# A change to a kernel

A Trainium2 kernel in raw Bass. Each change is traced through the code before it is run; then its result is given, and at the end why.

## The inputs

From the reference program:

~~~python
kernel_name = 'mk_perceiver_d1_seqx_r4_c825d0'
~~~

The reference program's inputs, by name, type and shape:

~~~text
x: float32 [32, 32, 1024]
ctx_4096: float32 [32, 257, 1024]
L0_xattn_Wq: float32 [1024, 1024]
L0_xattn_Wk: float32 [1024, 256]
L0_xattn_Wv: float32 [1024, 256]
L0_xattn_Wo: float32 [1024, 1024]
L0_attn_eta: float32 [1]
L0_ffn_gate_w: float32 [1024, 8]
L0_ffn_expert_w: float32 [8, 1024, 1024]
~~~

## The kernel

This version passes the check below. Parts that the changes do not touch are left out, as marked.

~~~python
from contextlib import ExitStack
import concourse.bass as bass
from concourse import mybir
ALU = mybir.AluOpType
ACT = mybir.ActivationFunctionType
AXX = mybir.AxisListType.X
F32 = mybir.dt.float32
F32R = mybir.dt.float32r
U32 = mybir.dt.uint32
I32 = mybir.dt.int32
P = 128
B = 32
SQ = 32
SK = 257
D = 1024
KC = D // P
NH, NG, DH = 32, 8, 32
REP = NH // NG
KV = NG * DH
NT = B * SQ // P
BT = P // SQ
SCALE = DH ** -0.5
EPS = 1e-5
E = 8
SKP = SK + 1
PASSES = ((0, 0), (0, 1), (1, 0))
SLOT = KC * D
SLOT_BYTES = 4 * SLOT
HIGH0, HIGH1, LOW0, LOW1, STAGE = (i * SLOT_BYTES for i in range(5))
class Shared:
    def __init__(self, nc, ctx):
        sb = lambda *a: ctx.enter_context(nc.sbuf_tensor(*a))
        sem = lambda n: ctx.enter_context(nc.semaphore(n))
        self.ident = sb("ident", [P, P], F32)
        base = nc.sbuf_base
        sb("shared_map", [P, 4 * SLOT + 4 * D], F32)
        self.at = lambda name, offset, shape, dtype=F32: nc.alloc_sbuf_tensor_at(name, shape, dtype, offset=base + offset)
        self.wkv = [self.at("wkv_" + part, HIGH1 + i * SLOT_BYTES // 2, [P, KC, 2 * KV], F32R) for i, part in enumerate("hl")]
        self.cx = self.at("cx", STAGE, [P, 2, 2, D])
        self.oT = self.at("oT", HIGH0, [P, KC, B * SQ])
        self.wo = [self.at("wo_h", HIGH1, [P, KC, D], F32R), self.at("wo_l", LOW1, [P, KC, D], F32R)]
        self.w = [self.at("w_h", HIGH0, [P, 2 * SLOT], F32R), self.at("w_l", LOW0, [P, 2 * SLOT], F32R)]
        self.y_pos = sb("y_pos", [P, 2 * NT], I32)
        self.wts = sb("wts", [P, 2 * NT], F32)
        self.tiles = sb("tiles", [1, 5, COLS], I32)
        self.banks = [ctx.enter_context(nc.psum_tensor(f"bank{i}", [P, 512], F32)) for i in range(8)]
        self.chunk_loaded = [sem(f"chunk_loaded{c}") for c in range(KC)]
# ... lines 48 to 53 stand in the diff
    for t in range(head):
        step(t, t % 2)
    with eng.Fori(0, pairs) as i:
        step(2 * i + head, head % 2)
        step(2 * i + head + 1, (head + 1) % 2)
    for t in range(head + 2 * pairs, n):
        step(t, t % 2)
def wait_apart(eng, sem, value, passed):
    eng.wait_ge(sem, value)
    if not known(value):
        eng.sem_inc(passed, 1)
def known(t):
    return isinstance(t, int)
class Norm:
    def __init__(self, nc, ctx, name):
        self.stats = ctx.enter_context(nc.sbuf_tensor(name + "_stats", [P, 2, 6], F32))
        self.mean_var = ctx.enter_context(nc.sbuf_tensor(name + "_mean_var", [P, 2], F32))
        self.rstd = ctx.enter_context(nc.sbuf_tensor(name + "_rstd", [P, 1], F32))
        self.var_eps = ctx.enter_context(nc.sbuf_tensor(name + "_var_eps", [P, 1], F32))
        self.minus_half = ctx.enter_context(nc.sbuf_tensor(name + "_minus_half", [P, 1], F32))
        self.eps_added = ctx.enter_context(nc.semaphore(name + "_eps_added"))
        self.passed = ctx.enter_context(nc.semaphore(name + "_passed"))
        self.stats_ready = ctx.enter_context(nc.semaphore(name + "_stats_ready"))
        self.var_ready = ctx.enter_context(nc.semaphore(name + "_var_ready"))
        self.rstd_ready = ctx.enter_context(nc.semaphore(name + "_rstd_ready"))
    def on_vector(self, dve, t, out, src):
        for h in range(2):
            dve.bn_stats(self.stats[:, h, :], src[:, h * 512:(h + 1) * 512]).then_inc(self.stats_ready, 1)
        wait_apart(dve, self.stats_ready, 2 * t + 2, self.passed)
        dve.bn_aggr(self.mean_var[:, :], self.stats[:, :, :].rearrange("p a b -> p (a b)")).then_inc(self.var_ready, 1)
        dve.wait_ge(self.rstd_ready, t + 1)
        return dve.tensor_scalar(out, src, self.mean_var[:, 0:1], self.rstd[:, 0:1], ALU.subtract, ALU.mult)
    def start_gpsimd(self, pool):
        pool.memset(self.minus_half[:, :], -0.5).then_inc(self.eps_added, 1)
        pool.wait_ge(self.eps_added, 1)
    def on_gpsimd(self, pool, t):
        wait_apart(pool, self.var_ready, t + 1, self.passed)
# ... lines 91 to 93 left out
def queries(nc, sh, x, wq, wk, wv, context, q_dram, cl):
    with ExitStack() as ctx:
        sb = lambda *a: ctx.enter_context(nc.sbuf_tensor(*a))
        sem = lambda n: ctx.enter_context(nc.semaphore(n))
        ident, banks, wkv, cx, chunk_loaded, cx_loaded = sh.ident, sh.banks, sh.wkv, sh.cx, sh.chunk_loaded, sh.cx_loaded
        wkv_raw = sh.at("wkv_raw", STAGE, [P, KC, 2 * KV])
        wq_raw = sh.at("wq_raw", HIGH0, [P, KC, D])
        wq_s = [sh.at("wq_h", LOW0, [P, KC, D], F32R), sh.at("wq_l", LOW1, [P, KC, D], F32R)]
# ... lines 102 to 122 left out
        def _(sp):
            def load_x(t, par):
                sp.dma_start(x_in[:, par, :], x[bass.ts(t, P), :]).then_inc(x_loaded[par], 16)
# ... lines 126 to 137 left out
            sp.dma_start(cl[:, :], context[:, 2 * P, :]).then_inc(sh.cl_loaded, 16)
# ... lines 139 to 152 left out
        def _(act):
# ... lines 154 to 180 left out
            def store_q(t, par):
                act.wait_ge(qT_l_ready, t + 1)
                for part in range(2):
                    act.dma_start(q_dram[part, bass.ds(t, 1)].rearrange("a p n -> p (a n)"),
# ... lines 185 to 199 left out
        def _(dve):
# ... lines 201 to 205 left out
            def xT_low(t, par):
                for h in range(2):
                    dve.wait_ge(xT_h_ready, 2 * t + h + 1)
                    dve.tensor_tensor(xT[1][:, par, h * 512:(h + 1) * 512], xT_ps[h][:, :],
                                      xT[0][:, par, h * 512:(h + 1) * 512].bitcast(F32), ALU.subtract).then_inc(xT_l_ready, 1)
            def qT_low(t, par):
# ... lines 212 to 214 left out
                for h in range(2):
                    for m in range(4):
                        o = dve.scalar_tensor_tensor(out=by_batch(qT[1][:, par, :])[:, 4 * h + m],
                                                     in0=qT_ps[h][:, m * P:(m + 1) * P].rearrange("p (b q) -> p b q", q=SQ),
                                                     scalar=SCALE, in1=by_batch(qT[0][:, par, :])[:, 4 * h + m].bitcast(F32),
                                                     op0=ALU.mult, op1=ALU.subtract)
# ... lines 221 to 224 left out
            for c in range(KC):
                dve.wait_ge(wq_h_ready, c + 1)
                dve.tensor_tensor(wq_s[1][:, c, :], wq_raw[:, c, :], wq_s[0][:, c, :].bitcast(F32), ALU.subtract).then_inc(wq_ready, 1)
            def step(t, par):
# ... lines 229 to 232 left out
                if known(t) and t == 0:
                    dve.wait_ge(wkv_h_ready, KC)
                    for c in range(KC):
                        dve.tensor_tensor(wkv[1][:, c, :], wkv_raw[:, c, :], wkv[0][:, c, :].bitcast(F32),
                                          ALU.subtract).then_inc(wkv_l_ready, 1)
# ... lines 238 to 283 left out
def context_rows(context, b):
    return context[bass.ds(b, 1), 0:2 * P, :].rearrange("o (p a) n -> p (o a n)", a=2)
# ... lines 286 to 305 left out
def cross_attention(nc, sh, context, wo, q_dram, k_dram, vlast_dram, cl):
    with ExitStack() as ctx:
        sb = lambda *a: ctx.enter_context(nc.sbuf_tensor(*a))
        sem = lambda n: ctx.enter_context(nc.semaphore(n))
        ident, banks, wkv, cx, oT, wo_s, chunk_loaded, cx_loaded = (
            sh.ident, sh.banks, sh.wkv, sh.cx, sh.oT, sh.wo, sh.chunk_loaded, sh.cx_loaded)
        half = SLOT_BYTES // 2
        cT = [sh.at("cT_" + part, LOW0 + i * half, [P, 2, KC, 2 * P], F32R) for i, part in enumerate("hl")]
        kT = [sh.at("kT_" + part, LOW1 + i * half, [P, 2, 2, SKP], F32R) for i, part in enumerate("hl")]
        clT = [sh.at("clT_" + part, LOW1 + i * half + 16 * SKP, [P, KC, P], F32R) for i, part in enumerate("hl")]
        zeros = sh.at("zeros", LOW1 + 16 * SKP + 4 * KC * P, [P, 512])
        vl_sb = sh.at("vl_sb", LOW1 + half + 16 * SKP + 4 * KC * P, [B, KV])
        assert 16 * SKP + 4 * KC * P + 4 * 512 <= half
        wo_raw = [sh.at("wo_raw0", STAGE, [P, KC // 2, D]), sh.at("wo_raw1", LOW0, [P, KC // 2, D])]
# ... lines 320 to 349 left out
        passed = sem("passed1")
# ... lines 351 to 361 left out
        def _(sp):
# ... lines 363 to 368 left out
            def step(b, par):
# ... lines 370 to 381 left out
                for part, ready in enumerate((kT_h_ready, kT_l_ready)):
                    if part == 0:
                        wait_apart(sp, klast_ready, 2 * b + 2, passed)
# ... lines 385 to 399 left out
        def _(pool):
# ... lines 401 to 406 left out
            def q_of_batch(b, part):
                return q_dram[part, bass.ds(b // BT, 1), :, bass.ds((b % BT) * NG * SQ, NG * SQ)].rearrange("o (g d) n -> d (o g) n", g=4)
            def step(b, par):
                st = Stages(b)
                if st.project:
# ... lines 412 to 414 left out
                    for part in range(2):
                        pool.tensor_copy(kT[part][:, par, :, SK - 1:SK], kl[part][:, :, bass.ds(b, 1)].bitcast(F32)).then_inc(klast_ready, 1)
                if st.heads:
                    if not known(b) or b >= 3:
                        pool.wait_ge(o_done, b - 2)
                    pool.dma_start(vl[:, 1 - par, :], vlast_dram[bass.ds(b - 1, 1)].rearrange("o s n -> s (o n)")).then_inc(vl_loaded[1 - par], 16)
# ... lines 421 to 429 left out
        def _(act):
# ... lines 431 to 452 left out
            def step(b, par):
                st = Stages(b)
                for s in range(NG):
                    if st.heads:
                        act.wait_ge(max_done, NG * (b - 1) + s + 1)
                        act.activation(prob[:, 1 - par, s, 0:SK], s_ps[s % 2][:, 0:SK], ACT.Exp, bias=nmax[:, 1 - par, s:s + 1],
# ... lines 459 to 470 left out
                    if s == 5 and st.rest:
                        act.wait_ge(o_turned, b - 1)
                        act.activation(oT[:, :, bass.ds((b - 2) * SQ, SQ)],
# ... lines 474 to 482 left out
        def _(dve):
            def context_low(b, par, m):
                dve.wait_ge(cT_h_ready, 4 * b + m + 1)
                high = cT[0][:, par, 2 * m:2 * m + 2, :].rearrange("p a n -> p (a n)").bitcast(F32)
                dve.tensor_tensor(cT[1][:, par, 2 * m:2 * m + 2, :].rearrange("p a n -> p (a n)"), cT_ps[m % 2][:, :],
                                  high, ALU.subtract).then_inc(cT_l_ready, 1)
            dve.wait_ge(clT_h_ready, 1)
            dve.tensor_tensor(clT[1][:, :, 0:B], cT_ps[0][:, 0:KC * B].rearrange("p (k b) -> p k b", b=B),
                              clT[0][:, :, 0:B].bitcast(F32), ALU.subtract).then_inc(clT_l_ready, 1)
            dve.wait_ge(kl_h_ready, 1)
            dve.tensor_tensor(kl[1][:, :, :].rearrange("p j b -> p (j b)"), k_ps[:, 0:2 * B],
                              kl[0][:, :, :].rearrange("p j b -> p (j b)").bitcast(F32), ALU.subtract).then_inc(kl_l_ready, 1)
            for m in range(4):
                context_low(0, 0, m)
            def step(b, par):
                st = Stages(b)
                for s in range(NG):
# ... lines 500 to 505 left out
                    if s == 3 and st.project:
# ... lines 507 to 509 left out
                        dve.tensor_tensor(kT[1][:, par, :, 0:2 * P], k_ps[:, :].rearrange("p (j n) -> p j n", j=2),
                                          kT[0][:, par, :, 0:2 * P].bitcast(F32), ALU.subtract).then_inc(kT_l_ready, 1)
# ... lines 512 to 522 left out
                    for c in wo_chunks(b, s):
# ... lines 524 to 527 left out
                        dve.tensor_tensor(wo_s[1][:, c, :], wo_loaded(c), wo_s[0][:, c, :].bitcast(F32), ALU.subtract).then_inc(wo_l_ready, 1)
            over_batches(dve, step)
        @block.tensor
        def _(pe):
# ... lines 532 to 584 left out
            pe.wait_ge(sh.cl_loaded, 16)
# ... lines 586 to 655 left out
ROWS = (E - 1) * B * SQ + (COLS - E + 1) * P
def mixing(nc, sh, x, eta, gate, expert_w, x3_dram, n_dram, slot_dram):
    with ExitStack() as ctx:
        sb = lambda *a: ctx.enter_context(nc.sbuf_tensor(*a))
        sem = lambda n: ctx.enter_context(nc.semaphore(n))
        ident, banks, oT, wo_s, chunk_loaded = sh.ident, sh.banks, sh.oT, sh.wo, sh.chunk_loaded
        w_h_ready, w_l_ready, y_pos, wts, tiles = sh.w_h_ready, sh.w_l_ready, sh.y_pos, sh.wts, sh.tiles
        raw = sh.at("expert0_raw", HIGH1, [P, KC, D])
        expert0 = [sh.w[part][:, 0:SLOT].rearrange("p (c n) -> p c n", n=D) for part in range(2)]
        ot = [sb("ot_h", [P, 2, KC, P], F32R), sb("ot_l", [P, 2, KC, P], F32R)]
        x_in, x2 = sh.at("x_in2", STAGE, [P, 2, D]), sh.at("x2", STAGE + 8 * D, [P, 2, D])
# ... lines 667 to 678 left out
        scale = sb("scale", [P, 2, 1], F32)
# ... lines 680 to 683 left out
        gap = sb("gap", [P, 1], F32)
        egap = sb("egap", [P, 1], F32)
# ... lines 686 to 688 left out
        before = sb("before", [P, E], F32)
        ranked = sb("ranked", [P, E], F32)
        row = sb("row", [P, 2, E], F32)
        slot = sb("slot", [P, 2 * NT], I32)
# ... lines 693 to 696 left out
        token = sb("token", [P, NT], I32)
        zero_slots = sb("zero_slots", [P, ROWS // P], I32)
# ... lines 699 to 703 left out
        first = sb("first", [P, E], F32)
        zero8 = sb("zero8", [P, E], F32)
        cut = sb("cut", [P, E], F32)
        slot_f = sb("slot_f", [P, 2 * NT], F32)
        behind = sb("behind", [P, 2 * NT, E], F32)
        cuts = sb("cuts", [P, 2 * NT, E], F32)
        cut_of = sb("cut_of", [P, 2 * NT], F32)
        tile_iota = sb("tile_iota", [1, COLS], F32)
        reached = sb("reached", [1, COLS, E], F32)
        start = sb("start", [1, COLS, E], F32)
        e_f = sb("e_f", [1, 2, COLS], F32)
        f_f = sb("f_f", [1, 2, COLS], F32)
        norm2 = Norm(nc, ctx, "norm2")
        norm3 = Norm(nc, ctx, "norm3")
        o_ps, t_ps, r_ps, g_ps, e_ps = banks[0:2], banks[2:4], banks[4:6], banks[6], banks[7]
        x_loaded = [sem("x2_loaded0"), sem("x2_loaded1")]
        small_loaded, slots_zeroed = sem("small_loaded"), sem("slots_zeroed")
        consts = sem("consts")
        ot_h_ready, ot_l_ready, xo_done, x2_ready, y_ready = sem("ot_h_ready"), sem("ot_l_ready"), sem("xo_done"), sem("x2_ready"), sem("y_ready")
        t_done, t_copied, g_done, blocks, low_ready, prob_ready, probT_ready = (
            sem("t_done"), sem("t_copied"), sem("g_done"), sem("blocks"), sem("low_ready"), sem("prob_ready"), sem("probT_ready"))
        psr_ready, scale_ready, r_done, z_ready, x3_ready, n_ready = (
            sem("psr_ready"), sem("scale_ready"), sem("r_done"), sem("z_ready"), sem("x3_ready"), sem("n_ready"))
        x3_stored = [sem("x3_stored0"), sem("x3_stored1")]
        gate_done, logits_ready, route, gap_ready, egap_ready, both_ready, rank_done, rows_ready = (
            sem("gate_done"), sem("logits_ready"), sem("route"), sem("gap_ready"), sem("egap_ready"), sem("both_ready"),
            sem("rank_done"), sem("rows_ready"))
        scattered, counted, plan, passed = sem("scattered"), sem("counted"), sem("plan"), sem("passed2")
        N_STEPS = NT + 3
        def steps(eng, step):
            pipelined(eng, N_STEPS, step, head=3, tail=4)
        def on(t, lag):
# ... lines 736 to 742 stand in the diff
            return 2 * t - 3
        @block.sync
        def _(sp):
            def load_x(t, par):
                sp.dma_start(x_in[:, par, :], x[bass.ts(t, P), :]).then_inc(x_loaded[par], 16)
            load_x(0, 0)
            load_x(1, 1)
            sp.dma_start(gate_sb[:, :, :], gate.rearrange("(c p) e -> p c e", p=P)).then_inc(small_loaded, 16)
            sp.dma_start(eta_sb[:, :], eta.rearrange("(a b) -> a b", a=1).to_broadcast([P, 1])).then_inc(small_loaded, 16)
            sp.wait_ge(consts, 10)
            sp.dma_start(slot_dram.rearrange("(p n) o -> p (n o)", p=P), zero_slots[:, :]).then_inc(slots_zeroed, 16)
            def step(t, par):
                if (not known(t) or t >= 1) and (not known(t) or t + 1 < NT) and not (known(t) and t < 1):
                    sp.wait_ge(x2_ready, 2 * t)
                    load_x(t + 1, 1 - par)
                if known(t) and t == NT:
                    sp.wait_ge(xo_done, 2 * NT)
                    for c in range(KC):
                        sp.dma_start(raw[:, c, :], expert_w[0, c * P:(c + 1) * P, :]).then_inc(chunk_loaded[c], 16)
                if on(t, 2):
                    sp.wait_ge(n_ready, t - 1)
                    sp.dma_start(n_dram[bass.ds((t - 2) * P, P), :], n[:, par, :]).then_inc(x3_stored[par], 16)
                    sp.dma_start(x3_dram[bass.ds((t - 2) * P, P), :], x3[:, par, :]).then_inc(x3_stored[par], 16)
            steps(sp, step)
            for par in range(2):
                sp.wait_ge(x3_stored[par], 32 * NT // 2)
        @block.gpsimd
        def _(pool):
            pool.memset(probT[:, :], 0.0).then_inc(consts, 1)
            pool.memset(ones[:, :], 1.0).then_inc(consts, 1)
            pool.memset(before[:, :], 0.0).then_inc(consts, 1)
            pool.memset(zero_slots[:, :], 0).then_inc(consts, 1)
            pool.memset(zero8[:, :], 0.0).then_inc(consts, 1)
            pool.iota(expert_iota[:, :], [[1, E]], base=0, channel_multiplier=0, allow_small_or_imprecise_dtypes=True).then_inc(consts, 1)
            pool.iota(region[:, :], [[B * SQ, E]], base=0, channel_multiplier=0, allow_small_or_imprecise_dtypes=True).then_inc(consts, 1)
            pool.iota(token[:, :], [[P, NT]], base=0, channel_multiplier=1).then_inc(consts, 1)
            pool.iota(steps128[:, :, :], [[0, E], [P, NT]], base=0, channel_multiplier=0, allow_small_or_imprecise_dtypes=True).then_inc(consts, 1)
            pool.iota(tile_iota[:, :], [[1, COLS]], base=0, channel_multiplier=0, allow_small_or_imprecise_dtypes=True).then_inc(consts, 1)
            pool.wait_ge(consts, 10)
            pool.affine_select(out=earlier[:, :], in_=ones[:, :], compare_op=ALU.is_gt, fill=0.0, base=0,
                               pattern=[[1, P]], channel_multiplier=-1).then_inc(consts, 1)
            norm2.start_gpsimd(pool)
            norm3.start_gpsimd(pool)
            pool.wait_ge(slots_zeroed, 16)
            def step(t, par):
                if on(t, 1):
                    norm2.on_gpsimd(pool, t - 1)
                if on(t, 2):
                    for h in range(2):
                        pool.wait_ge(z_ready, 2 * (t - 2) + h + 1)
                        if h == 0 and (not known(t) or t >= 4):
                            pool.wait_ge(x3_stored[par], (t - 2 - par) * 16)
                        pool.tensor_tensor(x3[:, par, h * 512:(h + 1) * 512], x2[:, par, h * 512:(h + 1) * 512],
                                           x3z[:, par, h * 512:(h + 1) * 512], ALU.add).then_inc(x3_ready, 1)
                    norm3.on_gpsimd(pool, t - 2)
                if on(t, 3):
                    wait_apart(pool, rows_ready, t - 2, passed)
                    for c in range(2):
                        pool.indirect_dma_start(slot_dram, bass.IndirectOffsetOnAxis(ap=slot_of(t - 3, c), axis=0),
                                                token_of(t - 3), None).then_inc(scattered, 16)
            def slot_of(t, c):
                return slot[:, bass.ds(2 * t + c, 1)]
            def token_of(t):
                return token[:, bass.ds(t, 1)]
# ... lines 807 to 812 stand in the diff
                if not known(t) or t >= 2:
                    act.wait_ge(xo_done, 2 * t - 2)
                act.activation(ot[0][:, par, :, :], oT[:, :, bass.ds(t * P, P)], ACT.Copy).then_inc(ot_h_ready, 1)
            ot_high(0, 0)
            def copy_turned(dst, number):
                for h in range(2):
                    act.wait_ge(t_done, 2 * number + h + 1)
                    act.activation(dst[:, h * 512:(h + 1) * 512], t_ps[h][:, :], ACT.Copy).then_inc(t_copied, 1)
            def step(t, par):
                if on(t, -1) and on(t, 0):
                    ot_high(t + 1, 1 - par)
                if on(t, 1):
                    if not known(t) or t >= 2:
                        act.wait_ge(g_done, t - 1)
                    copy_turned(yT, turned_before(t))
                if on(t, 2):
# ... lines 829 to 841 stand in the diff
            steps(act, step)
        @block.vector
        def _(dve):
            def ot_low(t, par):
                dve.wait_ge(ot_h_ready, t + 1)
                dve.tensor_tensor(ot[1][:, par, :, :], oT[:, :, bass.ds(t * P, P)], ot[0][:, par, :, :].bitcast(F32), ALU.subtract).then_inc(ot_l_ready, 1)
            ot_low(0, 0)
            dve.wait_ge(consts, 11)
            dve.wait_ge(small_loaded, 32)
            def step(t, par):
                if on(t, 1):
                    dve.wait_ge(x_loaded[1 - par], (t - 2 + par) * 8 + 16)
                    if not known(t) or t >= 3:
                        dve.wait_ge(x3_ready, 2 * (t - 3) + 2)
                    for h in range(2):
                        dve.wait_ge(xo_done, 2 * (t - 1) + h + 1)
# ... lines 858 to 865 stand in the diff
                    for h in range(2):
# ... lines 867 to 876 stand in the diff
                        q = slice(b * SQ, (b + 1) * SQ)
                        dve.tensor_copy(scores[q, :], g_ps[q, q]).then_inc(blocks, 1)
                    dve.wait_ge(blocks, 4 * t)
                    dve.tensor_reduce(low[:, :], scores[:, :], AXX, ALU.min).then_inc(low_ready, 1)
                    dve.wait_ge(prob_ready, t)
                    dve.reciprocal(scale[:, 1 - par, :], psum_row[:, :]).then_inc(psr_ready, 1)
                    if not known(t) or t >= 2:
                        dve.wait_ge(r_done, 2 * (t - 1))
                    for b in range(BT):
                        q = slice(b * SQ, (b + 1) * SQ)
                        o = dve.transpose(probT[q, q], prob[q, :])
# ... lines 888 to 898 stand in the diff
            def route_tile(t):
                c = 12 * t
                dve.wait_ge(gate_done, t + 1)
                chain(dve.tensor_copy(logits[:, :], e_ps[:, 0:E]), c + 1)
                chain(dve.max(top[:, :], logits[:, :]), c + 2)
                dve.tensor_tensor(gap[:, :], top[:, 1:2], top[:, 0:1], ALU.subtract).then_inc(gap_ready, 1)
                chain(dve.max_index(top_i[:, :], top[:, :], logits[:, :]), c + 3)
                chain(dve.tensor_copy(chosen_f[:, :], top_i[:, 0:2]), c + 4)
                for k in range(2):
                    chain(dve.tensor_scalar(hot[:, k, :], expert_iota[:, :], chosen_f[:, k:k + 1], None, ALU.is_equal), c + 5 + k)
                dve.tensor_tensor(both[:, :], hot[:, 0, :], hot[:, 1, :], ALU.add).then_inc(both_ready, 1)
            def rank_tile(t):
                c = 12 * t
                dve.wait_ge(egap_ready, t + 1)
                chain(dve.tensor_scalar(chosen_f[:, 0:1], egap[:, :], 1.0, None, ALU.add), c + 7)
                chain(dve.reciprocal(wts[:, bass.ds(2 * t, 1)], chosen_f[:, 0:1]), c + 8)
                dve.tensor_tensor(wts[:, bass.ds(2 * t + 1, 1)], egap[:, :], wts[:, bass.ds(2 * t, 1)], ALU.mult)
                dve.wait_ge(rank_done, t + 1)
                chain(dve.tensor_tensor(ranked[:, :], e_ps[:, 64:64 + E], region[:, :], ALU.add), c + 9)
                dve.tensor_tensor(before[:, :], before[:, :], both[:, :], ALU.add)
                chain(dve.tensor_tensor(row[:, :, :], hot[:, :, :], ranked[:, :].unsqueeze(1).to_broadcast([P, 2, E]), ALU.mult), c + 10)
                chain(dve.tensor_reduce(slot_f[:, bass.ds(2 * t, 2)], row[:, :, :], AXX, ALU.add), c + 11)
                chain(dve.tensor_copy(slot[:, bass.ds(2 * t, 2)], slot_f[:, bass.ds(2 * t, 2)]), c + 12)
                dve.sem_inc(rows_ready, 1)
            steps(dve, step)
            pc = [0]
            def then(o):
                pc[0] += 1
                o.then_inc(plan, 1)
                dve.wait_ge(plan, pc[0])
            dve.wait_ge(counted, 1)
            then(dve.tensor_copy(counts[:, :], e_ps[:, 0:E]))
            then(dve.tensor_tensor(over[:, :, :], counts[:, :].unsqueeze(2).to_broadcast([P, E, NT]), steps128[:, :, :], ALU.is_gt))
# ... lines 932 to 937 left out
            then(dve.tensor_tensor(first[:, :], first[:, :], n_tiles1[:, :], ALU.subtract))
# ... lines 939 to 944 left out
            then(dve.tensor_tensor(f_f[:, 1, :], tile_iota[:, :], e_f[:, 1, :], ALU.subtract))
# ... lines 946 to 949 left out
            then(dve.tensor_tensor(f_f[:, 0, :], e_f[:, 0, :], e_f[:, 1, :], ALU.mult))
            then(dve.tensor_copy(tiles[:, 2, :], f_f[:, 0, :]))
            then(dve.scalar_tensor_tensor(out=cut[:, :], in0=first[:, :], scalar=-float(P), in1=region[:, :], op0=ALU.mult, op1=ALU.add))
            then(dve.tensor_tensor(behind[:, :, :], slot_f[:, :].unsqueeze(2).to_broadcast([P, 2 * NT, E]),
                                   region[:, :].unsqueeze(1).to_broadcast([P, 2 * NT, E]), ALU.is_ge))
            then(dve.tensor_tensor(cuts[:, :, :], behind[:, :, :], cut[:, :].unsqueeze(1).to_broadcast([P, 2 * NT, E]), ALU.mult))
            then(dve.tensor_reduce(cut_of[:, :], cuts[:, :, :], AXX, ALU.max))
            then(dve.tensor_tensor(behind[:, :, 0], slot_f[:, :], cut_of[:, :], ALU.subtract))
            then(dve.tensor_copy(y_pos[:, :], behind[:, :, 0]))
        @block.tensor
        def _(pe):
            def product(t, par, unit):
                h = unit // 4
                if unit == 0:
                    pe.wait_ge(ot_l_ready, t + 1)
                if unit % 4 == 0 and (not known(t) or t >= 1):
                    pe.wait_ge(x2_ready, 2 * (t - 1) + h + 1)
                for k in range(unit % 4 * 2, unit % 4 * 2 + 2):
                    for m, (a, b) in enumerate(PASSES):
                        o = pe.matmul(o_ps[h][:, :], ot[a][:, par, k, :], wo_s[b][:, k, h * 512:(h + 1) * 512],
                                      start=(k == 0 and m == 0), stop=(k == KC - 1 and m == 2))
                if unit % 4 == 3:
                    o.then_inc(xo_done, 1)
            def turn(src, number):
                for k in range(KC):
                    if k % 4 == 0 and (not known(number) or number >= 1):
                        pe.wait_ge(t_copied, 2 * (number - 1) + k // 4 + 1)
                    o = pe.transpose(t_ps[k // 4][:, k % 4 * P:(k % 4 + 1) * P], src[:, k * P:(k + 1) * P], ident[:, :])
                    if k % 4 == 3:
                        o.then_inc(t_done, 1)
            def step(t, par):
                if known(t) and t == 1:
# ... lines 982 to 988 stand in the diff
                    if unit == 2 and on(t, 2):
                        pe.wait_ge(probT_ready, t - 1)
                        for h in range(2):
                            if not known(t) or t >= 3:
                                pe.wait_ge(z_ready, 2 * (t - 3) + h + 1)
                            pe.matmul(r_ps[h][:, :], probT[:, :], y[:, par, h * 512:(h + 1) * 512], start=True, stop=True).then_inc(r_done, 1)
                    if unit == 4 and on(t, 1):
                        pe.wait_ge(y_ready, t)
                        turn(y[:, 1 - par, :], turned_before(t))
                    if unit == 6 and on(t, 2):
                        pe.wait_ge(n_ready, t - 1)
                        turn(n[:, par, :], turned_before(t) + (1 if on(t, 1) else 0))
                    if unit == 6 and on(t, 1):
                        pe.wait_ge(t_copied, 2 * turned_before(t) + 2)
                        if not known(t) or t >= 2:
                            pe.wait_ge(blocks, 4 * (t - 1))
                        for k in range(KC):
                            o = pe.matmul(g_ps[:, 0:P], yT[:, k * P:(k + 1) * P], yT[:, k * P:(k + 1) * P], start=(k == 0), stop=(k == KC - 1))
                        o.then_inc(g_done, 1)
                    if on(t, 0):
                        product(t, par, unit)
                if on(t, 2):
                    pe.wait_ge(t_copied, 2 * (turned_before(t) + (1 if on(t, 1) else 0)) + 2)
                    if not known(t) or t >= 3:
                        pe.wait_ge(rows_ready, t - 2)
                    for k in range(KC):
                        o = pe.matmul(e_ps[:, 0:E], nT[:, k * P:(k + 1) * P], gate_sb[:, k, :], start=(k == 0), stop=(k == KC - 1))
                    o.then_inc(gate_done, 1)
            steps(pe, step)
            pe.wait_ge(rows_ready, NT)
            pe.matmul(e_ps[:, 0:E], ones[:, :], before[:, :], start=True, stop=True).then_inc(counted, 1)
def experts(nc, sh, expert_w, n_dram, slot_dram, x3_dram, y_dram, raw):
    with ExitStack() as ctx:
        sb = lambda *a: ctx.enter_context(nc.sbuf_tensor(*a))
# ... lines 1023 to 1033 stand in the diff
        def entry(eng, i, what, most):
            return eng.value_load(tiles[0:1, what, bass.ds(i, 1)], min_val=0, max_val=most)
        def steps(eng, step, unused=None):
            def step_if_used(i, par):
                if known(i) and i < E:
                    step(i, par)
                    return
                used = entry(eng, i, 3, 1)
                with eng.If(used > 0):
                    step(i, par)
                if unused:
                    with eng.If(used < 1):
                        unused(i, par)
            pipelined(eng, MT, step_if_used, head=3, tail=2)
        block = ctx.enter_context(nc.Block())
        @block.sync
# ... lines 1050 to 1055 stand in the diff
                for c in range(KC):
                    sp.wait_ge(w_l_ready, KC * e - KC + c + 1)
                    load_chunk(e, c)
            for c in range(KC):
                sp.wait_ge(w_l_ready, KC * (E - 1) + c + 1)
                sp.dma_start(raw[:, c, :], x3_dram[c * P:(c + 1) * P, :]).then_inc(sh.x3_loaded, 16)
        @block.gpsimd
        def _(pool):
            def first_row(i):
                e = entry(pool, i, 0, E - 1)
                j = entry(pool, i, 1, COLS - E)
                return pool.snap(e * (B * SQ) + j * P, min_val=0, max_val=ROWS - P)
            def load_idx(i, par):
                pool.dma_start(idx[:, par:par + 1], slot_dram[bass.ds(first_row(i), P), :]).then_inc(idx_loaded, 16)
# ... lines 1070 to 1091 stand in the diff
            pool.wait_ge(idx_loaded, used * 16 + 48)
            pool.wait_ge(y_stored, 16 * MT)
        @block.scalar
        def _(act):
            def rows_high(i, par):
                if not known(i) or i >= 2:
                    act.wait_ge(y_done, 2 * i - 2)
                for h in range(2):
                    act.wait_ge(gT_done, 2 * i + h + 1)
                    act.activation(gT[0][:, par, h * 512:(h + 1) * 512], t_ps[h][:, :], ACT.Copy).then_inc(gT_h_ready, 1)
            def split_high(e, slot):
                for c in range(KC):
                    act.wait_ge(chunk_loaded[c], 16 * e + 48)
                    act.activation(w[0][:, bass.ds(slot + c * D, D)], raw[:, c, :], ACT.Copy).then_inc(w_h_ready, 1)
            rows_high(0, 0)
            def step(i, par):
                rows_high(i + 1, 1 - par)
                flag = entry(act, i, 2, 1)
                e = entry(act, i, 0, E - 1)
                with act.If(flag > 0):
                    if not known(i) or i >= 1:
                        act.wait_ge(y_done, 2 * i)
                    split_high(e + 1, (e + 1) % 2 * SLOT)
                if not known(i) or i >= 2:
                    act.wait_ge(y_stored, 16 * i - 16)
                act.wait_ge(y_done, 2 * i + 1)
                act.activation(y_sb[:, par, 0:512], y_ps[par][0][:, :], ACT.Copy).then_inc(y0_copied, 1)
            steps(act, step)
        @block.vector
        def _(dve):
            def rows_low(i, par):
                for h in range(2):
                    dve.wait_ge(gT_h_ready, 2 * i + h + 1)
                    dve.tensor_tensor(gT[1][:, par, h * 512:(h + 1) * 512], t_ps[h][:, :],
                                      gT[0][:, par, h * 512:(h + 1) * 512].bitcast(F32), ALU.subtract).then_inc(gT_l_ready, 1)
            def split_low(e, slot):
                for c in range(KC):
                    dve.wait_ge(w_h_ready, KC * e + c + 1)
                    dve.tensor_tensor(w[1][:, bass.ds(slot + c * D, D)], raw[:, c, :],
                                      w[0][:, bass.ds(slot + c * D, D)].bitcast(F32), ALU.subtract).then_inc(w_l_ready, 1)
            rows_low(0, 0)
            def step(i, par):
# ... lines 1134 to 1138 left out
                if not known(i) or i >= 2:
                    dve.wait_ge(y_stored, 16 * i - 16)
                dve.wait_ge(y_done, 2 * i + 2)
                dve.tensor_copy(y_sb[:, par, 512:D], y_ps[par][1][:, :]).then_inc(y1_copied, 1)
            steps(dve, step)
        @block.tensor
        def _(pe):
            def turn(i, par):
                pe.wait_ge(xg_loaded, 16 * i + 16)
                for k in range(KC):
                    if k % 4 == 0 and (not known(i) or i >= 1):
                        pe.wait_ge(gT_l_ready, 2 * i - 1 + k // 4)
                    o = pe.transpose(t_ps[k // 4][:, k % 4 * P:(k % 4 + 1) * P], xg[:, par, k * P:(k + 1) * P], ident[:, :])
# ... lines 1152 to 1154 left out
            def step(i, par):
                e = entry(pe, i, 0, E - 1)
                slot = pe.snap(e % 2 * SLOT, min_val=0, max_val=SLOT)
                pe.wait_ge(w_l_ready, KC * e + KC)
# ... lines 1159 to 1162 left out
                for unit in range(KC):
                    h = unit // 4
                    if unit == 4:
                        turn(i + 1, 1 - par)
                    for k in range(unit % 4 * 2, unit % 4 * 2 + 2):
                        for n, (a, b) in enumerate(PASSES):
                            o = pe.matmul(y_ps[par][h][:, :], gT[a][:, par, k * P:(k + 1) * P],
                                          w[b][:, bass.ds(slot + (k * D + h * 512), 512)],
                                          start=(k == 0 and n == 0), stop=(k == KC - 1 and n == 2))
                    if unit % 4 == 3:
                        o.then_inc(y_done, 1)
            steps(pe, step)
def combine(nc, sh, y_dram, out, raw):
    assert KC == NT
    with ExitStack() as ctx:
        sem = lambda n: ctx.enter_context(nc.semaphore(n))
        x3, y_pos, wts = raw, sh.y_pos, sh.wts
        yy = sh.at("yy", HIGH0, [P, 2 * NT, D])
# ... lines 1181 to 1184 left out
        def _(pool):
            for t in range(NT):
                for k in range(2):
                    pool.indirect_dma_start(yy[:, 2 * t + k, :], None, y_dram, bass.IndirectOffsetOnAxis(
                        ap=y_pos[:, 2 * t + k:2 * t + k + 1], axis=0)).then_inc(y_loaded[t], 16)
        @block.vector
        def _(dve):
            dve.wait_ge(sh.x3_loaded, 16 * NT)
# ... lines 1193 to 1205 left out
def program(nc, x, context, wq, wk, wv, wo, eta, gate, expert_w, out):
    scratch = lambda name, shape, dt: nc.dram_tensor(name, shape, dt, kind="Internal").ap()
# ... lines 1208 to 1211 left out
    n_dram = scratch("n_scratch", [B * SQ, D], F32)
    slot_dram = scratch("slot_scratch", [ROWS, 1], I32)
    y_dram = scratch("y_scratch", [MT * P, D], F32)
    with ExitStack() as ctx:
        sh = Shared(nc, ctx)
        with nc.sbuf_tensor("cl", [B, D], F32) as cl:
            queries(nc, sh, x, wq, wk, wv, context, q_dram, cl)
            cross_attention(nc, sh, context, wo, q_dram, k_dram, vlast_dram, cl)
        mixing(nc, sh, x, eta, gate, expert_w, x3_dram, n_dram, slot_dram)
        with nc.sbuf_tensor("raw", [P, KC, D], F32) as raw:
            experts(nc, sh, expert_w, n_dram, slot_dram, x3_dram, y_dram, raw)
            combine(nc, sh, y_dram, out, raw)
# ... lines 1224 to 1246 left out
~~~

## The check

Each version is built for the chip and then run in the instruction-level simulator with its race detector on. The run must end, and the outputs must be finite and agree with the reference within bounds. A version can fail by a data race, a semaphore race, a deadlock, NaN or inf, wrong values, a read of memory that it has not written, or a refusal by the build. The simulator fills memory that was never written with NaN and refuses most reads of bytes that still belong to an earlier tile.

## Change 1, to the kernel above

~~~diff
--- before.py
+++ after.py
@@ -48,6 +48,9 @@
         self.cl_loaded, self.cx_loaded = sem("cl_loaded"), [sem("cx_loaded0"), sem("cx_loaded1")]
         self.w_h_ready, self.w_l_ready = sem("w_h_ready"), sem("w_l_ready")
         self.x3_loaded = sem("x3_loaded")
+        self.idx = sb("idx", [P, 2], I32)
+        self.xg = self.at("xg", STAGE, [P, 2, D])
+        self.idx_loaded, self.xg_loaded = sem("idx_loaded"), sem("xg_loaded")
 def pipelined(eng, n, step, head=1, tail=1):
     assert head % 2 == 1
     pairs = (n - head - tail) // 2
@@ -736,7 +739,7 @@
             return not known(t) or 0 <= t - lag < NT
         block = ctx.enter_context(nc.Block())
         def expert0_chunks(t):
-            return range(KC // 2 * (t - NT - 1), KC // 2 * (t - NT)) if known(t) and t > NT else ()
+            return {NT + 1: range(0, 5), NT + 2: range(5, KC)}.get(t, ()) if known(t) else ()
         def turned_before(t):
             if known(t):
                 return sum((0 <= s - 1 < NT) + (0 <= s - 2 < NT) for s in range(t))
@@ -807,6 +810,12 @@
             for t in range(N_STEPS):
                 step(t, t % 2)
             pool.wait_ge(scattered, 16 * 2 * NT)
+            pool.dma_start(sh.idx[:, 0:1], slot_dram[0:P, :]).then_inc(sh.idx_loaded, 16)
+            pool.wait_ge(x2_ready, 2 * NT)
+            for par in range(2):
+                pool.wait_ge(x3_stored[par], 32 * NT // 2)
+            pool.wait_ge(sh.idx_loaded, 16)
+            pool.indirect_dma_start(sh.xg[:, 0, :], None, n_dram, bass.IndirectOffsetOnAxis(ap=sh.idx[:, 0:1], axis=0)).then_inc(sh.xg_loaded, 16)
         @block.scalar
         def _(act):
             def ot_high(t, par):
@@ -829,13 +838,13 @@
                     if not known(t) or t >= 3:
                         act.wait_ge(gate_done, t - 2)
                     copy_turned(nT, turned_before(t) + (1 if on(t, 1) else 0))
+                if on(t, 3):
+                    act.wait_ge(gap_ready, t - 2)
+                    act.activation(egap[:, :], gap[:, :], ACT.Exp).then_inc(egap_ready, 1)
                 if on(t, 1):
                     act.wait_ge(low_ready, t)
                     act.activation(prob[:, :], scores[:, :], ACT.Exp, bias=low[:, 0:1], scale=-1.0,
                                    accum_out=psum_row[:, :]).then_inc(prob_ready, 1)
-                if on(t, 3):
-                    act.wait_ge(gap_ready, t - 2)
-                    act.activation(egap[:, :], gap[:, :], ACT.Exp).then_inc(egap_ready, 1)
                 for c in expert0_chunks(t):
                     act.wait_ge(chunk_loaded[c], 48)
                     act.activation(expert0[0][:, c, :], raw[:, c, :], ACT.Copy).then_inc(w_h_ready, 1)
@@ -858,8 +867,6 @@
                         dve.tensor_tensor(x2[:, 1 - par, h * 512:(h + 1) * 512], o_ps[h][:, :], x_in[:, 1 - par, h * 512:(h + 1) * 512], ALU.add).then_inc(x2_ready, 1)
                     dve.wait_ge(x2_ready, 2 * t)
                     norm2.on_vector(dve, t - 1, y[:, 1 - par, :], x2[:, 1 - par, :]).then_inc(y_ready, 1)
-                if on(t, 3):
-                    route_tile(t - 3)
                 if on(t, 2):
                     if not known(t) or t >= 4:
                         dve.wait_ge(x3_stored[par], (t - 2 - par) * 16)
@@ -867,10 +874,18 @@
                         dve.wait_ge(r_done, 2 * (t - 2) + h + 1)
                         dve.scalar_tensor_tensor(out=x3z[:, par, h * 512:(h + 1) * 512], in0=r_ps[h][:, :], scalar=scale[:, par, :],
                                                  in1=y[:, par, h * 512:(h + 1) * 512], op0=ALU.mult, op1=ALU.add).then_inc(z_ready, 1)
+                if on(t, 3):
+                    route_tile(t - 3)
+                if on(t, 2):
                     dve.wait_ge(x3_ready, 2 * (t - 2) + 2)
                     norm3.on_vector(dve, t - 2, n[:, par, :], x3[:, par, :]).then_inc(n_ready, 1)
                 if on(t, -1) and on(t, 0):
                     ot_low(t + 1, 1 - par)
+                for c in expert0_chunks(t):
+                    dve.wait_ge(w_h_ready, c + 1)
+                    dve.tensor_tensor(expert0[1][:, c, :], raw[:, c, :], expert0[0][:, c, :].bitcast(F32), ALU.subtract).then_inc(w_l_ready, 1)
+                if on(t, 3):
+                    rank_tile(t - 3)
                 if on(t, 1):
                     dve.wait_ge(g_done, t)
                     for b in range(BT):
@@ -888,11 +903,6 @@
                     o.then_inc(probT_ready, 1)
                     dve.wait_ge(psr_ready, t)
                     dve.tensor_scalar(scale[:, 1 - par, :], scale[:, 1 - par, :], eta_sb[:, 0:1], None, ALU.mult).then_inc(scale_ready, 1)
-                if on(t, 3):
-                    rank_tile(t - 3)
-                for c in expert0_chunks(t):
-                    dve.wait_ge(w_h_ready, c + 1)
-                    dve.tensor_tensor(expert0[1][:, c, :], raw[:, c, :], expert0[0][:, c, :].bitcast(F32), ALU.subtract).then_inc(w_l_ready, 1)
             def chain(o, count):
                 o.then_inc(route, 1)
                 wait_apart(dve, route, count, passed)
@@ -982,7 +992,7 @@
                     pe.wait_ge(consts, 11)
                     pe.wait_ge(small_loaded, 32)
                 for unit in range(KC):
-                    if unit == 5 and on(t, 3):
+                    if unit == 7 and on(t, 3):
                         pe.wait_ge(both_ready, t - 2)
                         pe.matmul(e_ps[:, 64:64 + E], earlier[:, :], both[:, :], start=True, stop=False)
                         pe.matmul(e_ps[:, 64:64 + E], ones[:, :], before[:, :], start=False, stop=True).then_inc(rank_done, 1)
@@ -1023,11 +1033,11 @@
         sem = lambda n: ctx.enter_context(nc.semaphore(n))
         ident, banks, w, tiles, chunk_loaded, w_h_ready, w_l_ready = (
             sh.ident, sh.banks, sh.w, sh.tiles, sh.chunk_loaded, sh.w_h_ready, sh.w_l_ready)
-        idx = sb("idx", [P, 2], I32)
         gT = [sb("gT_h", [P, 2, D], F32R), sb("gT_l", [P, 2, D], F32R)]
-        xg, y_sb = sh.at("xg", STAGE, [P, 2, D]), sh.at("y_sb", STAGE + 8 * D, [P, 2, D])
+        idx, xg, idx_loaded, xg_loaded = sh.idx, sh.xg, sh.idx_loaded, sh.xg_loaded
+        y_sb = sh.at("y_sb", STAGE + 8 * D, [P, 2, D])
         t_ps, y_ps = banks[0:2], [banks[2:4], banks[4:6]]
-        idx_loaded, xg_loaded, y_stored = sem("idx_loaded"), sem("xg_loaded"), sem("y_stored")
+        y_stored = sem("y_stored")
         gT_done, gT_h_ready, gT_l_ready = sem("gT_done"), sem("gT_h_ready"), sem("gT_l_ready")
         y_done, y0_copied, y1_copied = sem("y_done"), sem("y0_copied"), sem("y1_copied")
         passed = sem("passed3")
@@ -1050,6 +1060,7 @@
         def _(sp):
             def load_chunk(e, c):
                 sp.dma_start(raw[:, c, :], expert_w[bass.ds(e, 1), c * P:(c + 1) * P, :].rearrange("o p n -> p (o n)")).then_inc(chunk_loaded[c], 16)
+            sp.wait_ge(xg_loaded, 32)
             for c in range(KC):
                 load_chunk(1, c)
             with sp.Fori(2, E) as e:
@@ -1070,22 +1081,23 @@
             def gather(i, par):
                 wait_apart(pool, idx_loaded, 16 * i + 16, passed)
                 pool.indirect_dma_start(xg[:, par, :], None, n_dram, bass.IndirectOffsetOnAxis(ap=idx[:, par:par + 1], axis=0)).then_inc(xg_loaded, 16)
-            for i in range(2):
-                load_idx(i, i)
-                gather(i, i)
-                pool.wait_ge(xg_loaded, 16 * i + 16)
+            load_idx(1, 1)
+            pool.wait_ge(xg_loaded, 16)
+            gather(1, 1)
             load_idx(2, 0)
             def step(i, par):
+                if known(i) and i == 0:
+                    pool.wait_ge(xg_loaded, 32)
                 pool.wait_ge(gT_done, 2 * i + 2)
                 gather(i + 2, par)
                 pool.wait_ge(xg_loaded, 16 * i + 48)
                 load_idx(i + 3, 1 - par)
                 pool.wait_ge(y0_copied, i + 1)
                 pool.wait_ge(y1_copied, i + 1)
+                if not known(i) or i >= 1:
+                    pool.wait_ge(y_stored, 16 * i)
                 store(i, par)
             def store(i, par):
-                if not known(i) or i >= 1:
-                    pool.wait_ge(y_stored, 16 * i)
                 pool.dma_start(y_dram[bass.ds(i * P, P), :], y_sb[:, par, :]).then_inc(y_stored, 16)
             steps(pool, step, unused=store)
             used = pool.value_load(tiles[0:1, 4, 0:1], min_val=E, max_val=MT)
~~~

### Trace

1. The diff, hunk by hunk.
- Shared: `idx`, `xg` (at STAGE), `idx_loaded` and `xg_loaded` become shared.
- `expert0_chunks`: the 4+4 split becomes chunks 0..4 at t=9 and 5..7 at t=10 (NT=8).
- mixing Pool tail: loads index tile 0 and gathers `xg[:, 0]`.
- mixing ACT: `egap` moves ahead of `prob`.
- mixing DVE: `route_tile` moves behind the z operations; expert0's low part and `rank_tile` move ahead of the `g_done` block, whose last instruction writes `scale`.
- mixing PE: the rank matmuls (bank 7) move from unit 5 to unit 7.
- experts: local names go, SP waits for `xg_loaded` 32, the Pool prologue starts at tile 1, and the `y_stored` wait moves from `store` into `step`.

2. Shared names. `xg` lies on `x_in2` at STAGE. Does the early gather overwrite live x rows? The Pool waits `x2_ready` 2*NT=16, which is the last DVE read of `x_in`, so all eight tiles are consumed. `n_dram` is complete because each `x3_stored[par]` must reach 128 (two DMAs, four tiles, 16 each). `slot_dram` is complete by `scattered` 256, and `idx_loaded` 16 precedes the gather's index read. Closed.

3. Experts' Pool. `load_idx(1, 1)` brings `idx_loaded` to 32, `xg_loaded` 16 is waited, then `gather(1, 1)` waits 16*1+16=32. `load_idx(2, 0)` overwrites `idx[:, 0]` after gather 0 has landed. Step 0 waits `xg_loaded` 32, then gather 2 waits `idx_loaded` 48 and `xg_loaded` 16*0+48=48 is waited next. The counts agree. SP's wait for 32 is met by Pool work that does not need SP, so no cycle arises.

4. The moved `y_stored` wait. `unused=store` now issues without it. Can a count be filled early? ACT and DVE wait `16 * i - 16` only in used steps, and the last used step's Pool part waits `y0_copied` and `y1_copied` before any unused store. The final wait is the full 16*MT, and the stores only read `y_sb` and write distinct rows. Closed.

5. Does the new DVE order deadlock? Steps run t=0..10, with the loop over 3..6. At t=5 DVE does norm2(4), z(3) on `r_done` 7 and 8 from PE unit 2, and route(2) on `gate_done` 3, which PE gave at the end of step 4. Then come norm3(3), `ot_low(6)` and rank(2). `rank_done` 3 comes from unit 7, after unit 6 needs `n_ready` 4 and the y copies, both earlier. `egap_ready` 3 needs ACT past the nT copy, which needs unit 6's turn, again after norm3. ACT's `prob` needs `low_ready` 5, after rank on DVE, and rank does not need it. No cycle.

6. At t=9, DVE waits `w_h_ready` 1..5. ACT reaches those after nT and `egap`, fed by route(6) and norm3(7), both ahead on DVE. At t=10 chunks 5..7 follow the same path. `chunk_loaded` 48 is fed by SP after `xo_done` 16, so oT at HIGH0 is no longer read when ACT writes there. Closed.

7. Bank 7. The rank matmul with `start=True` waits `both_ready`, which follows the chained copy of `e_ps[:, 0:E]`. The gate matmul waits `rows_ready` t-2, after `ranked` has been read. No DVE access meets a PE write there.

8. The move also takes the chained waits away from between `scale`'s write and its read. The writer is `dve.tensor_scalar(scale[:, 1 - par, :], ...).then_inc(scale_ready, 1)`, now the last DVE instruction of a step. The reader is the next step's `scalar_tensor_tensor` with `scalar=scale[:, par, :]`. No printed line waits on `scale_ready`. What orders them?

9. First trip: step 1 writes `scale[:, 0]`; step 2 (par 0) reads it. Between them step 2 runs x2 and `dve.wait_ge(x2_ready, 4)`, a completion of later DVE instructions, then `stats_ready`. DVE executes in strict FIFO, so that later completion covers the earlier write. Middle trip: step 5 writes slot 0 and step 6 reads slot 0, with `x2_ready` 12 between. Covered.

10. Last trip: step 8 (par 0) writes `scale[:, 1]`. Step 9 (par 1) has `on(9, 1)` false, since 8 < 8 fails, so x2, its wait and norm2 all vanish. `on(9, 2)` is true (7). `expert0_chunks(8)` is empty, and rank(5) now precedes the scale write. The DVE stream is therefore: write of `scale[:, 1]`, wait `x3_stored[1]` 96, wait `r_done` 15, read of `scale[:, 1]`.

11. Could those two waits carry the order indirectly? `r_done` 15 comes from PE step 9 unit 2, which waits `probT_ready` 8 and `z_ready` 13. The eighth `probT_ready` is raised by the transpose before `wait_ge(psr_ready, 8)` and before the scale write; `z_ready` 13 belongs to step 8's z. `x3_stored[1]` 96 concerns tiles up to 5. Neither follows the write.

12. Was the pair ordered before the change? In step 8 `rank_tile(5)` stood after the scale write and waited on `route` for later DVE results, and `route_tile(6)` with its chain stood before z in step 9. Both are now on the wrong side of the pair. The Trainium skill's VectorE page says that DRAIN does not make a same-engine read-after-write safe, and names a `[P,1]` value used as the next operation's scalar operand as read stale. The neighbouring `wait_ge(psr_ready, t)` guards the same kind of pair.

13. Other single buffers: `prob`, `psum_row` and `low` are rewritten only after `low_ready` of the next step or on DVE itself, behind waits. `egap` is rewritten only after the next `gap_ready`, which follows rank's reads. Nothing more opens.

14. Weighing: gather, counts and step order close. The tile-7 read of `scale[:, 1]` at t=9 has no completion wait behind its write on any schedule. The forecast is a data race on `scale`; the doubt left is whether the detector treats back-to-back VectorE instructions as ordered.

Verdict before the run: it fails with a data race (chance of passing: 19 in 100).

### Result

The version failed with a data race.

~~~text
RaceCondition: Single-core race (core 0)
READ(scale) without proper synchronization with prior op WRITE(scale) which is DVE instruction #1060, but this READ is only synchronized with DVE instructions through #1059.
Prior Instruction I-5276 : DVE TensorScalarPtr wait:S[psr_ready]>=8 out=[dt.float32@scale_set+1:[[2, 128], [1, 1]]] in=[dt.float32@scale_set+1:[[2, 128], [1, 1]], dt.float32@eta_sb_set:[[1, 128], [1, 1]]] op0=AluOpType.mult reverse0=False op1=AluOpType.bypass reverse1=False apply_transpose=False is_tensor_scalar_addr=False is_scalar_tensor_tensor=False is_tensor_tensor_scan=False negate_second_output=False  update:S[scale_ready]++1
Current Instruction I-5279 : DVE TensorScalarPtr wait:S[r_done]>=15 out=[dt.float32@n_set+1024:[[2048, 128], [1, 512]]] in=[dt.float32@bank4_set:[[512, 128], [1, 512]], dt.float32@scale_set+1:[[2, 128], [1, 1]], dt.float32@y_set+1024:[[2048, 128], [1, 512]]] op0=AluOpType.mult reverse0=False op1=AluOpType.add reverse1=False apply_transpose=False is_tensor_scalar_addr=False is_scalar_tensor_tensor=True is_tensor_tensor_scan=False negate_second_output=False  update:S[z_ready]++1
~~~

## Trying a fix

Steps 8 to 12 of the trace found it: the WRITE(scale) is #1060, step 8's multiply into `scale_set+1`, and the reader in step 9 is covered only through #1059, its `r_done` 15 notwithstanding. A repair must supply the wait on `scale_ready` before z.

~~~diff
--- before.py
+++ after.py
@@ -871,4 +871,5 @@
                     if not known(t) or t >= 4:
                         dve.wait_ge(x3_stored[par], (t - 2 - par) * 16)
+                    dve.wait_ge(scale_ready, t - 1)
                     for h in range(2):
                         dve.wait_ge(r_done, 2 * (t - 2) + h + 1)
~~~

`scale_ready` rises once in each of steps 1 to 8, so step t finds t - 1 there: 1 at step 2, 8 at step 9. The write stands earlier in the same queue, so the wait cannot deadlock, and the next increment comes after it. No other reordered pair on DVE appears open. The remaining risk is a second fault hidden behind the first, in the early gather or in the unused stores without a `y_stored` wait. Chance of passing: 82 in 100.

The patched version passed the check.

The pass confirms that waiting for `scale_ready` closes the pair and that the check finds no second fault in the gather or the stores; it was not run on a chip. The patch cures the fault and gives up no part of the change: in steps 2 to 8 the `x2_ready` wait already gives this order. "A repair must supply the wait on `scale_ready`" is too narrow: a wait for any later DVE completion, as `x2_ready` gives, also orders the pair.

## Why change 1 failed

In the passing kernel `rank_tile(5)`, behind the write, and `route_tile(6)`, ahead of the read, waited on `route` for later DVE completions. The deciding rule: on VectorE a same-engine read-after-write needs a wait that covers the write, or an explicit drain; the VectorE page of the Trainium skill says that its DRAIN does not make such a pair safe. A hazard of this kind is real on a chip, where it was measured with no wait between the two operations; whether the `r_done` wait would hide it in time was not run.

The trace in hindsight. The forecast was right, by the right cause. Step 10 decided it, with steps 11 and 12, and these hold.

The result settles the doubt left in step 14: the detector does not treat successive VectorE instructions as ordered. It also fits step 9, since the first report falls at t=9. The patched version keeps the early gather and the moved `y_stored` wait, so steps 2 to 4 stand in the simulator. No deciding step rested on left-out lines.

To carry over. When blocks are reordered on VectorE, list for each buffer that one VectorE instruction writes and a later one reads, small scalars included, which completion wait stood between the write and the read, and test the pipeline's last steps, where a conditional block that carried the wait drops out.
